# A change to a kernel

A Trainium2 kernel in raw Bass. Each change is traced through the code before it is run; then its result is given, and at the end why.

## The inputs

From the reference program:

~~~python
kernel_name = 'mk_conv_seq_d2_conv_nhwc768_r4_cd877f'
~~~

The reference program's inputs, by name, type and shape:

~~~text
x: float32 [8, 16, 16, 192]
L0_conv_qkv_w: float32 [192, 576]
L0_conv_qkv_b: float32 [576]
L0_conv_proj_w: float32 [192, 192]
L0_conv_proj_b: float32 [192]
L0_conv_rel_pos_h: float32 [27, 16]
L0_conv_rel_pos_w: float32 [27, 16]
L0_conv_norm1_w: float32 [192]
L0_conv_norm1_b: float32 [192]
L0_conv_norm2_w: float32 [192]
L0_conv_norm2_b: float32 [192]
L0_conv_fc1_w: float32 [192, 768]
L0_conv_fc1_b: float32 [768]
L0_conv_fc2_w: float32 [768, 192]
L0_conv_fc2_b: float32 [192]
L1_conv_wq: float32 [192, 576]
L1_conv_bq: float32 [576]
L1_conv_wk: float32 [192, 576]
L1_conv_bk: float32 [576]
L1_conv_wv: float32 [192, 576]
L1_conv_bv: float32 [576]
L1_conv_rel_pos_0: float32 [31, 48]
L1_conv_rel_pos_1: float32 [31, 48]
L1_conv_wo: float32 [576, 192]
L1_conv_bo: float32 [192]
L1_conv_ln1_scale: float32 [192]
L1_conv_ln1_offset: float32 [192]
L1_conv_ln2_scale: float32 [192]
L1_conv_ln2_offset: float32 [192]
L1_conv_w1: float32 [192, 768]
L1_conv_b1: float32 [768]
L1_conv_w2: float32 [768, 192]
L1_conv_b2: float32 [192]
~~~

## The kernel

This version passes the check below. Parts that the changes do not touch are left out, as marked.

~~~python
from contextlib import ExitStack
import numpy as np
import concourse.bass as bass
from concourse import mybir
F32 = mybir.dt.float32
F32R = mybir.dt.float32r
ALU = mybir.AluOpType
ACT = mybir.ActivationFunctionType
AX = mybir.AxisListType
P = 128
B, H, W, C = 8, 16, 16, 192
# ... lines 12 to 17 stand in the diff
HEADS = 12
WS = 14
D0 = C // HEADS
D1 = 48
GH0 = CH // D0
NPAIR = HEADS // 2
N0 = WS * WS
HT0 = N0 // 2
NREM = T - N0
# ... lines 27 to 35 left out
class Img:
    def __init__(self, pair, par):
        self.pair, self.par = pair, par
    def at(self, per, k):
        return self.pair * (2 * per) + (self.par * per + k)
# ... lines 41 to 46 left out
    def parity(self):
# ... lines 48 to 70 left out
def build(nc, a, out):
    with ExitStack() as ctx:
        def sb(name, shape, dt=F32):
            return ctx.enter_context(nc.sbuf_tensor(name, shape, dt))
# ... lines 75 to 77 left out
        def whole_and_low(name, shape):
            return lent(name, shape), sb(name + "_low", shape, F32R)
        def sem(name):
            return ctx.enter_context(nc.semaphore(name))
        bank = [ctx.enter_context(nc.psum_tensor(f"bank{i}", [P, 512], F32)) for i in range(8)]
        S_BANK, PT_BANK, O_BANK, G_BANK = bank[0:3], bank[3:5], bank[5], bank[6:8]
        Y_BANK = O_BANK
        x_all = sb("x_all", [P, B * NT, C])
        x_view = a["x"].rearrange("b (t r) w c -> (r w) (b t) c", t=NT)
        out_view = out.rearrange("b (t r) w c -> (r w) (b t) c", t=NT)
        ident = sb("ident", [P, P])
        early_sizes = {"KP0": HEADS * N0, "QR0_0": HEADS * RPAD, "QR0_1": HEADS * RPAD, "KR0_0": HEADS * NREM,
                       "KR0_1": HEADS * NREM, "V0_0": 2 * HEADS * 32, "V0_1": 2 * HEADS * 32,
# ... lines 91 to 98 stand in the diff
        def carve(rows, name, *shape):
            at = sum(list(early_sizes.values())[:list(early_sizes).index(name)])
            view = early[0:rows, at:at + early_sizes[name]]
            letters = "abc"[:len(shape)]
# ... lines 103 to 116 stand in the diff
        qb1 = sb("qb1", [CH, NPAIR])
        kb1 = sb("kb1", [CH, NPAIR])
        fc1b = [sb(f"fc1b{l}", [P, NM]) for l in range(2)]
        vb0 = sb("vb0", [P, 3])
        vb1 = sb("vb1", [P, NPAIR])
        obias = [sb(f"obias{l}", [P, C]) for l in range(2)]
        fc2b = [sb(f"fc2b{l}", [P, C]) for l in range(2)]
# ... lines 124 to 129 left out
        relw = [carve(CH, "relw_h0", WS, GH0, WS), carve(CH, "relw_w0", WS, GH0, WS)] + relw1
        fc1s = [(fc1w[l][:], high[f"fc1_{l}"][:], fc1_low[l][:]) for l in range(2)]
# ... lines 132 to 147 stand in the diff
        K1 = [sb(f"K_{i}", [K1ROWS, HEADS, T]) for i in range(2)]
        Q0, K0 = Q1, K1
        dense = [sb("dense_q", [CH, NPAIR, T]), sb("dense_k", [CH, NPAIR, T])]
        rel_dense = sb("rel_dense", [P, 3, T])
        QR0 = [carve(K1ROWS, f"QR0_{i}", HEADS, RPAD) for i in range(2)]
        KR0 = [carve(K1ROWS, f"KR0_{i}", HEADS, NREM) for i in range(2)]
        KP0 = carve(K1ROWS, "KP0", HEADS, N0)
        xr0 = sb("xr0", [CH, 2, NREM])
        xm0 = rel_dense[0:CH].rearrange("p g t -> p (g t)")[:, 0:2 * N0].rearrange("p (c t) -> p c t", c=2)
        V0 = [carve(HT0, f"V0_{i}", 2, HEADS, 32) for i in range(2)]
        VR0 = [carve(NREM, f"VR0_{i}", HEADS, 32) for i in range(2)]
# ... lines 159 to 165 left out
        AO0 = area[:, HEADS * 2 * N0 + NPAIR * P:HEADS * 2 * N0 + NPAIR * P + 3 * T].rearrange("p (q t) -> p q t", q=3)
        relnat = []
        for i, (n, rep, d) in enumerate(((27, GH0, D0), (27, GH0, D0), (31, 2, D1), (31, 2, D1))):
# ... lines 169 to 172 left out
        Pb = [sb(f"Pb{i}", [P, 2, T]) for i in range(3)]
        ld_x0 = sem("ld_x0")
        ld_x = sem("ld_x")
        ld_norm = sem("ld_norm")
# ... lines 177 to 186 stand in the diff
        zeroed_odd = sem("zeroed_odd")
        ld_rows1 = sem("ld_rows1")
# ... lines 189 to 201 left out
            return v[off:off + p * n].rearrange("(c p) -> p c", p=p)
        def bcast(v, n=P):
# ... lines 204 to 209 stand in the diff
        qkvb = a["L0_conv_qkv_b"]
        for_norm = [(ident[:], a["c_ident"])] + norm_loads(0, "L0_conv_norm1_w", "L0_conv_norm1_b")
# ... lines 212 to 214 left out
        first += [(qb0[:], col(qkvb, 2)), (kb0[:], col(qkvb, 2, C)),
                  (kpad0[:], qkvb[C:2 * C].rearrange("(h d) -> d h", d=D0))]
# ... lines 217 to 235 stand in the diff
                         a["L0_conv_proj_w"].rearrange("(q j d) n -> j d q n", j=4, d=D0)[j]))
            late.append((vb0[32 * j:32 * j + D0, :], qkvb[2 * C:].rearrange("(q j d) -> j d q", j=4, d=D0)[j]))
        for j in range(2):
            late.append((wo1[64 * j:64 * j + D1, :, :],
                         a["L1_conv_wo"].rearrange("(q j d) n -> j d q n", j=2, d=D1)[j]))
            late.append((vb1[64 * j:64 * j + D1, :], a["L1_conv_bv"].rearrange("(q j d) -> j d q", j=2, d=D1)[j]))
        def per_head(v):
            return v.unsqueeze(1).broadcast_to([v.shape[0], HEADS, v.shape[1]])
# ... lines 244 to 249 left out
        landed = {e: sem(f"landed_{e}") for e in ("pe", "dve", "pool", "sp")}
        def land(eng, name):
            eng.sem_inc(landed[name], 1)
        class Norm:
            def __init__(self, l, x_before):
# ... lines 255 to 258 left out
                self.xhat = sem(f"ln_xhat{l}")
            def dve_stats(self, eng, n):
# ... lines 261 to 264 left out
                eng.wait_ge(self.stats, n.at(2 * NT, NT))
                land(eng, "dve")
                for t in range(NT):
                    nc.vector.bn_aggr(lnag[:, t, :], lnst[:, t, :]).then_inc(self.stats, 1)
            def x(self, n, t):
                return x_all[:, bass.ds(n.at(NT, t), 1), :].rearrange("p a c -> p (a c)")
            def pool_rstd(self, eng, n):
                eng.wait_ge(self.stats, n.at(2 * NT, 2 * NT))
                land(eng, "pool")
                nc.gpsimd.tensor_scalar(lnve[:], lnag[:, :, 1], EPS, None, ALU.add).then_inc(self.eps, 1)
                eng.wait_ge(self.eps, n.at(1, 1))
                nc.gpsimd.tensor_tensor(lnrs[:], lnve[:], mhalf[:], ALU.pow).then_inc(self.rstd, 1)
            def dve_xhat(self, eng, n, transposed, per, k):
                eng.wait_ge(self.rstd, n.at(1, 1))
                if n.counts(per, k):
                    eng.wait_ge(transposed, n.at(per, k))
                for t in range(NT):
                    nc.vector.tensor_scalar(xhat[:, t, :], self.x(n, t), lnag[:, t, 0:1], lnrs[:, t:t + 1],
                                            ALU.subtract, ALU.mult).then_inc(self.xhat, 1)
        class Mlp:
            def __init__(self, l, func, x_sem, done, last):
                self.l, self.func, self.done, self.last = l, func, done, last
                self.norm = Norm(2 * l + 1, lambda n: (x_sem, n.at(1, 1)))
                self.xt = [sem(f"m{l}_xt{c}") for c in range(2)]
                self.xn = [sem(f"m{l}_xn{c}") for c in range(2)]
                self.xl = sem(f"m{l}_xl")
# ... lines 291 to 297 left out
            def act_weights(self, eng):
                whole, high, _ = fc1s[self.l]
                for half in (slice(0, MLP // 2), slice(MLP // 2, MLP)):
                    nc.scalar.copy(high[:, :, half], whole[:, :, half]).then_inc(self.whi, 1)
            def low_weights(self, eng, engine):
                whole, high, low = fc1s[self.l]
                for i, half in enumerate((slice(0, MLP // 2), slice(MLP // 2, MLP))):
                    eng.wait_ge(self.whi, i + 1)
                    engine.tensor_tensor(low[:, :, half], whole[:, :, half], high[:, :, half].bitcast(F32),
                                         ALU.subtract).then_inc(self.wlo, 1)
            def pe_norm(self, eng, n):
                for c in range(2):
                    if n.counts(2, 0):
# ... lines 311 to 325 stand in the diff
                eng.wait_ge(self.xt[1], n.at(1, 1))
# ... lines 327 to 349 stand in the diff
                    eng.wait_ge(self.h, n.at(NM, m + 1))
                    if n.counts(1, -1):
                        eng.wait_ge(self.y, n.at(1, -1))
                    nc.scalar.activation(hT[n.parity][:, m, :], self.hbank[(n.parity * NM + m) % 4][:, 0:T],
                                         self.func, bias=fc1b[self.l][:, m:m + 1]).then_inc(self.g, 1)
            def pe_down(self, eng, n):
                ybank = (O_BANK, S_BANK[2])[n.parity]
                eng.wait_ge(self.g, n.at(NM, NM))
                if n.counts(1, -1):
                    eng.wait_ge(self.done, n.at(1, -1))
# ... lines 360 to 364 left out
            def pool_back(self, eng, n):
                s, v = self.norm.x_before(n)
                eng.wait_ge(s, v)
                if n.counts(1, 0):
                    eng.wait_ge(self.done, n.at(1, 0))
                nc.gpsimd.tensor_tensor(xbias[:], x_all[:, bass.ds(n.at(NT, 0), NT), :],
                                        fc2b[self.l][:].unsqueeze(1).broadcast_to([P, NT, C]),
                                        ALU.add).then_inc(self.xb, 1)
            def dve_down(self, eng, n):
# ... lines 374 to 376 left out
                nc.vector.tensor_tensor(x_all[:, bass.ds(n.at(NT, 0), NT), :],
                                        ybank[:, 0:NT * C].rearrange("p (t c) -> p t c", t=NT), xbias[:],
                                        ALU.add).then_inc(self.done, 1)
            def start(self, eng, which, attention, part):
# ... lines 381 to 388 left out
                for b in range(2):
                    eng.wait_ge(attention.g_rdy[b], B * attention.G_USES[b])
# ... lines 391 to 458 left out
        class Attention:
            def __init__(self, l, x_before, done, units, pv_after):
# ... lines 461 to 481 left out
                self.g_rdy = [sem(s + "g0"), sem(s + "g1")]
# ... lines 483 to 490 left out
            def score_tiles(self, u):
                rows, cols, k = self.tiles(u)[0][0], self.tiles(u)[0][1], len(self.tiles(u))
# ... lines 493 to 498 left out
            def act_exp(self, eng, n, u):
# ... lines 500 to 503 left out
                rows, k, cols = sc.shape
# ... lines 505 to 508 left out
            def dve_norm(self, eng, n, u):
                rows, _, keep = self.tiles(u)[0]
# ... lines 511 to 514 left out
                for t in range(k):
                    nc.vector.tensor_scalar(Pb[u % 3][0:rows, t, 0:keep], Pb[u % 3][0:rows, t, 0:keep],
                                            rsum[0:rows, u % 3, t:t + 1], None, ALU.mult).then_inc(self.p_rdy, 1)
# ... lines 518 to 532 left out
            def g_free(self, eng, n, b, outs_before):
                if n.counts(self.G_OUTS[b], outs_before):
                    eng.wait_ge(self.g_out[b], n.at(self.G_OUTS[b], outs_before))
            def pe_transpose_x(self, eng, n):
                for c in range(2):
                    self.g_free(eng, n, c, 0)
                    for t in range(NT):
                        eng.wait_ge(self.norm.xhat, n.at(NT, t + 1))
                        mm = nc.tensor.transpose(G_BANK[c][0:CH, t * P:(t + 1) * P],
                                                 xhat[:, t, c * CH:(c + 1) * CH], ident[:])
                    mm.then_inc(self.g_rdy[c], 1)
            def act_xn(self, eng, n):
                eng.wait_ge(self.g_rdy[0], n.at(self.G_USES[0], 1))
# ... lines 546 to 559 stand in the diff
                    eng.wait_ge(self.g_out[b], n.at(self.G_OUTS[b], 1))
            def dve_stats(self, eng, n):
                self.norm.dve_stats(eng, n)
            def dve_xhat(self, eng, n):
                self.norm.dve_xhat(eng, n, self.g_rdy[1], self.G_USES[1], 1 - self.G_USES[1])
            def pool_xbias(self, eng, n):
                s, v = self.norm.x_before(n)
                eng.wait_ge(s, v)
                if n.counts(1, 0):
                    eng.wait_ge(self.done, n.at(1, 0))
                if isinstance(n.pair, int) and n.pair == 0:
                    eng.wait_ge(obias_done, 2)
                nc.gpsimd.tensor_tensor(xbias[:], x_all[:, bass.ds(n.at(NT, 0), NT), :],
                                        obias[self.l][:].unsqueeze(1).broadcast_to([P, NT, C]),
                                        ALU.add).then_inc(self.xb, 1)
            def dve_back(self, eng, n):
                eng.wait_ge(self.y, n.at(1, 1))
                eng.wait_ge(self.xb, n.at(1, 1))
                nc.vector.tensor_tensor(x_all[:, bass.ds(n.at(NT, 0), NT), :],
                                        Y_BANK[:, 0:NT * C].rearrange("p (t c) -> p t c", t=NT), xbias[:],
                                        ALU.add).then_inc(self.done, 1)
# ... lines 581 to 685 left out
        class Attention0(Attention):
# ... lines 687 to 731 left out
            def pe_values(self, eng, n, q):
# ... lines 733 to 735 left out
                if q == 0 and n.counts(1, 0):
                    eng.wait_ge(self.done, n.at(1, 0))
# ... lines 738 to 752 left out
            def act_ao(self, eng, n, q):
# ... lines 754 to 758 left out
                parts = ((ao[:, 0:WS, WS:W], N0, e), (ao[:, WS:H, 0:WS], N0 + e, e),
# ... lines 760 to 770 left out
            def pe_back(self, eng, n):
                eng.wait_ge(self.ao[0], n.at(9, 9))
                eng.wait_ge(self.ao[1], n.at(3, 3))
                if n.counts(1, 0):
                    eng.wait_ge(self.done, n.at(1, 0))
# ... lines 776 to 783 left out
            def act_xn(self, eng, n):
                eng.wait_ge(self.g_rdy[0], n.at(6, 1))
                for b in range(2):
                    if n.counts(self.G_USES[b], 0):
                        eng.wait_ge(self.g_rdy[b], n.at(self.G_USES[b], 0))
                nc.scalar.activation(*self.xn_views(0), ACT.Identity, scale=lnw[0][:, 0:1],
                                     bias=lnb[0][:, 0:1]).then_inc(self.xmain[0], 1)
                super().act_xn(eng, n)
            def dve_xn(self, eng, n):
                eng.wait_ge(self.g_rdy[1], n.at(5, 1))
                for b in range(2):
                    if n.counts(self.G_USES[b], 0):
                        eng.wait_ge(self.g_rdy[b], n.at(self.G_USES[b], 0))
                nc.vector.tensor_scalar(*self.xn_views(1), lnw[0][:, 1:2], lnb[0][:, 1:2],
                                        ALU.mult, ALU.add).then_inc(self.xmain[1], 1)
                super().dve_xn(eng, n)
            def pe_qk(self, eng, n, g):
                self.xn_ready(eng, n)
                for b in range(2):
# ... lines 803 to 809 stand in the diff
                if g == 0:
                    if n.counts(16 * 2 * GH0, 0):
                        eng.wait_ge(self.scat, n.at(16 * 2 * GH0, 0))
                    if n.counts(6, 0):
                        eng.wait_ge(self.g_rdy[0], n.at(6, 0))
                nc.scalar.activation(self.qd[:, g, :], G_BANK[0][0:CH, 0:T], ACT.Identity,
                                     bias=qb0[:, g:g + 1]).then_inc(self.g_out[0], 1)
            def dve_k(self, eng, n, g):
                eng.wait_ge(self.g_rdy[1], n.at(5, 2 + g))
# ... lines 819 to 821 left out
                nc.vector.tensor_scalar(self.kd[:, g, :], G_BANK[1][0:CH, 0:T], kb0[:, g:g + 1], D0 ** -0.5,
                                        ALU.add, ALU.mult).then_inc(self.g_out[1], 1)
            def pe_v(self, eng, n):
                for t in range(2):
# ... lines 826 to 830 left out
                    mm.then_inc(self.g_rdy[t], 1)
                self.g_free(eng, n, 0, 5)
                eng.wait_ge(self.xgath, n.at(3, 3))
# ... lines 834 to 836 left out
                mm.then_inc(self.g_rdy[0], 1)
            def act_v(self, eng, n):
                eng.wait_ge(self.g_rdy[0], n.at(6, 5))
# ... lines 840 to 843 left out
                eng.wait_ge(self.g_rdy[0], n.at(6, 6))
                nc.scalar.copy(VR0[n.parity][:, :, 0:D0], G_BANK[0][0:NREM, 0:C].rearrange("p (h d) -> p h d", d=D0))\
                  .then_inc(self.g_out[0], 1)
            def dve_v(self, eng, n):
                eng.wait_ge(self.g_rdy[1], n.at(5, 5))
# ... lines 849 to 853 left out
            def pe_rel(self, eng, n, b):
# ... lines 855 to 864 left out
                mm.then_inc(self.g_rdy[b], 1)
            def dve_rel(self, eng, n):
                eng.wait_ge(self.g_rdy[1], n.at(5, 4))
# ... lines 868 to 870 left out
                nc.vector.tensor_copy(self.reld[0].rearrange("p g (r c) -> p g r c", c=W),
                                      G_BANK[1][0:m, :].rearrange("p (r g c) -> p g r c", g=2, c=W)).then_inc(self.g_out[1], 1)
            def act_rel(self, eng, n):
                eng.wait_ge(self.g_rdy[0], n.at(6, 4))
# ... lines 875 to 877 left out
                nc.scalar.copy(self.reld[1].rearrange("p g (r c) -> p g r c", c=W),
                               G_BANK[0][0:m, :].rearrange("p (c g r) -> p g r c", g=2, r=H)).then_inc(self.g_out[0], 1)
            def scatter_rel(self, eng, p, heads):
                for h in heads:
# ... lines 882 to 888 stand in the diff
                    land(eng, "sp")
                    eng.wait_ge(self.g_out[1], n.at(5, 3))
                    land(eng, "sp")
                    if n.counts(self.NU, -self.NU):
                        eng.wait_ge(self.s_rdy, n.at(self.NU, -self.NU))
                    land(eng, "sp")
                    if n.counts(6, -6):
                        eng.wait_ge(self.gath, n.at(6, -6))
                    land(eng, "sp")
                    for h in range(GH0):
                        for src, dst in ((self.qd, Q0), (self.kd, K0)):
                            eng.dma_start(dst[p][0:D0, h:HEADS:GH0, :], src[h * D0:(h + 1) * D0, :, :]).then_inc(self.scat, 16)
                    eng.wait_ge(self.g_out[1], n.at(5, 4))
                    land(eng, "sp")
                    eng.wait_ge(self.g_out[0], n.at(6, 4))
                    land(eng, "sp")
                    self.scatter_rel(eng, p, range(GH0 // 2) if n.index0() else range(GH0))
# ... lines 906 to 911 stand in the diff
            def pool_front(self, eng, n):
                p, e = n.parity, EDGE * WS
                self.xn_ready(eng, n)
                if n.counts(6, 0):
                    eng.wait_ge(self.g_rdy[0], n.at(6, 0))
                land(eng, "pool")
                cuts = ((0, e, slice(0, WS), slice(WS, W)), (e, 2 * e, slice(WS, H), slice(0, WS)),
                        (2 * e, NREM, slice(WS, H), slice(WS, W)))
                def gather(dst, src, semaphore):
                    v = src.rearrange("p h (r c) -> p h r c", c=W)
# ... lines 922 to 928 stand in the diff
                land(eng, "pool")
                gather(KR0[p][0:D0], K0[p][0:D0], self.gath)
                eng.wait_ge(self.relscat, n.at(16 * 2 * GH0, 16 * 2 * GH0))
                land(eng, "pool")
                gather(QR0[p][0:K0ROWS], Q0[p][0:K0ROWS], self.gath)
            def setup(self):
# ... lines 935 to 938 left out
                self.xgath = sem("a0_xgather")
# ... lines 940 to 945 left out
        class Attention1(Attention):
# ... lines 947 to 974 left out
            def pe_values(self, eng, n, q):
# ... lines 976 to 978 left out
                if q == 0 and n.counts(1, 0):
                    eng.wait_ge(self.done, n.at(1, 0))
# ... lines 981 to 987 left out
            def act_ao(self, eng, n, q):
# ... lines 989 to 991 left out
                nc.scalar.copy(AO1[:, q, :], O_BANK[:, 0:T]).then_inc(self.ao[0], 1)
            def dve_ao(self, eng, n, q):
                pass
            def pe_back(self, eng, n):
                eng.wait_ge(self.ao[0], n.at(NPAIR, NPAIR))
                if n.counts(1, 0):
                    eng.wait_ge(self.done, n.at(1, 0))
                for t in range(NT):
                    for q in range(NPAIR):
                        mm = nc.tensor.matmul(Y_BANK[:, t * C:(t + 1) * C], AO1[:, q, t * P:(t + 1) * P],
                                              wo1[:, q, :], start=(q == 0), stop=(q == NPAIR - 1))
                mm.then_inc(self.y, 1)
            def act_xn(self, eng, n):
                eng.wait_ge(self.g_rdy[0], n.at(10, 1))
                for b in range(2):
# ... lines 1007 to 1013 stand in the diff
                for b in range(2):
# ... lines 1015 to 1034 stand in the diff
                if g == 0:
                    if n.counts(64, 0):
                        eng.wait_ge(self.scat, n.at(64, 0))
                    if n.counts(10, 0):
                        eng.wait_ge(self.g_rdy[1], n.at(10, 0))
                nc.scalar.activation(self.qd[:, g, :], G_BANK[0][0:CH, 0:T], ACT.Identity,
                                     bias=qb1[:, g:g + 1]).then_inc(self.g_out[0], 1)
            def dve_k(self, eng, n, g):
                eng.wait_ge(self.g_rdy[1], n.at(10, 2 + g))
# ... lines 1044 to 1046 left out
                nc.vector.tensor_scalar(self.kd[:, g, :], G_BANK[1][0:CH, 0:T], kb1[:, g:g + 1], D1 ** -0.5,
                                        ALU.add, ALU.mult).then_inc(self.g_out[1], 1)
            def pe_v(self, eng, n, t):
# ... lines 1050 to 1060 stand in the diff
                        G_BANK[b][:, 0:HEADS * D1 // 2].rearrange("p (h d) -> p h d", d=D1))
            def act_v(self, eng, n, t):
                eng.wait_ge(self.g_rdy[0], n.at(10, 9 + t))
# ... lines 1064 to 1066 left out
            def dve_v(self, eng, n, t):
                eng.wait_ge(self.g_rdy[1], n.at(10, 9 + t))
# ... lines 1069 to 1071 left out
            def pe_rel(self, eng, n):
                eng.wait_ge(self.g_out[0], n.at(11, 7))
                for b in range(2):
# ... lines 1075 to 1083 left out
                    mm.then_inc(self.g_rdy[b], 1)
            def rel_views(self, b, s):
                rows = slice(64 * s, 64 * s + 64)
                src = G_BANK[b][rows, 0:8 * 48]
                dst = self.reld[rows, :, :].rearrange("p g (r c) -> p g r c", c=W)
# ... lines 1089 to 1091 left out
            def act_rel(self, eng, n):
                eng.wait_ge(self.g_rdy[0], n.at(10, 8))
# ... lines 1094 to 1098 left out
            def dve_rel(self, eng, n):
                eng.wait_ge(self.g_rdy[1], n.at(10, 8))
# ... lines 1101 to 1105 left out
            def sp(self, eng):
                def image(n):
                    p = n.parity
                    if n.counts(self.NU, -self.NU):
                        eng.wait_ge(self.s_rdy, n.at(self.NU, -self.NU))
                    land(eng, "sp")
                    eng.wait_ge(self.g_out[0], n.at(11, 7))
                    land(eng, "sp")
                    for j in range(2):
                        eng.dma_start(Q1[p][0:D1, j:HEADS:2, :], self.qd[D1 * j:D1 * (j + 1), :, :]).then_inc(self.scat, 16)
                    eng.wait_ge(self.g_out[1], n.at(11, 7))
                    land(eng, "sp")
                    for j in range(2):
                        eng.dma_start(K1[p][0:D1, j:HEADS:2, :], self.kd[D1 * j:D1 * (j + 1), :, :]).then_inc(self.scat, 16)
                    for b in range(2):
                        eng.wait_ge(self.g_out[b], n.at(11, 9))
                        land(eng, "sp")
                    self.scatter_rel(eng, n, (0, 1))
                image(Img(0, 0))
                image(Img(0, 1))
                for pair in range(1, B // 2):
                    image(Img(pair, 0))
                    image(Img(pair, 1))
# ... lines 1129 to 1143 left out
            def start(self, eng, which, mlp, part):
# ... lines 1145 to 1154 left out
                else:
                    eng.wait_ge(mlp.h, NM * B)
                    (self.act_xn if which == "act" else self.dve_xn)(eng, n)
            def setup(self):
# ... lines 1159 to 1161 left out
                self.xl = sem("a1_xl")
# ... lines 1163 to 1171 left out
        a0 = Attention0(0, lambda n: (ld_x0 if n.index0() else ld_x, 16), xdone[0], L0_UNITS, {6 * q + 5: [q] for q in range(3)})
# ... lines 1173 to 1216 left out
        def dve_meanwhile(dve):
# ... lines 1218 to 1221 left out
            for l, (v, k) in enumerate(((vb0, 3), (vb1, NPAIR))):
                nc.vector.tensor_copy(vbc[l], v[:].unsqueeze(2).broadcast_to([P, k, P])).then_inc(prep_dve, 1)
            nc.vector.tensor_scalar(KP0[0:D0], kpad0[:].unsqueeze(2).broadcast_to([D0, HEADS, N0]), D0 ** -0.5, None,
                                    ALU.mult).then_inc(kpad_done, 1)
# ... lines 1226 to 1233 left out
        def act_weights1(act, n):
            if weights_at(n) is not None:
                whole, high, _ = attention1_weights[weights_at(n)]
                nc.scalar.copy(high, whole).then_inc(w1_high, 1)
        def pool_weights1(pool, n):
            if weights_at(n) is not None:
                whole, high, low = attention1_weights[weights_at(n)]
                pool.wait_ge(w1_high, weights_at(n) + 1)
                nc.gpsimd.tensor_tensor(low, whole, high.bitcast(F32), ALU.subtract).then_inc(w1_low, 1)
# ... lines 1243 to 1248 left out
        def _(sp):
            sp.dma_start(x_all[:, 0:NT, :], x_view[:, 0:NT, :]).then_inc(ld_x0, 16)
            for dst, src in for_norm:
                sp.dma_start(dst, src).then_inc(ld_norm, 16)
            for dst, src in first:
                sp.dma_start(dst, src).then_inc(ld_first, 16)
            sp.dma_start(x_all[:, NT:, :], x_view[:, NT:, :]).then_inc(ld_x, 16)
            sp.wait_ge(zeroed, len(zero_weights))
            sp.wait_ge(zeroed_even, 2)
            for dst, src in late:
                sp.dma_start(dst, src).then_inc(ld_zeroed, 16)
            def load_later():
                sp.wait_ge(zeroed_odd, 2)
                for dst, src in late_odd:
                    sp.dma_start(dst, src).then_inc(ld_odd, 16)
# ... lines 1264 to 1270 stand in the diff
            a1.sp(sp)
            for n in range(B):
                sp.wait_ge(xdone[3], n + 1)
                sp.dma_start(out_view[:, bass.ds(n * NT, NT), :], x_all[:, bass.ds(n * NT, NT), :]).then_inc(out_done, 16)
            sp.wait_ge(out_done, 16 * B)
# ... lines 1276 to 1281 stand in the diff
            for z in zero_pad:
                nc.gpsimd.memset(z, 0.0).then_inc(zeroed_pad, 1)
            pool.wait_ge(prep_pool, 1)
            def tables(pool):
                pool.wait_ge(zeroed_pad, 2)
                pool.wait_ge(zeroed_even, 2)
                for dst, src in first_rows:
                    pool.dma_start(dst, src).then_inc(ld_const, 16)
                pool.wait_ge(a0.norm.xhat, NT)
# ... lines 1291 to 1296 left out
                    instruction.then_inc(relw_w0_done, 1)
                pool.wait_ge(ld_const, 16 * len(first_rows))
# ... lines 1299 to 1304 stand in the diff
                nc.gpsimd.memset(v[:, :, :, D1:64], 0.0).then_inc(prep_pool, 1)
            a1.run_pool(pool, following=lambda e: m1.norm.pool_rstd(e, Img(0, 0)), started=True,
# ... lines 1307 to 1310 left out
        def _(pe):
            pe.wait_ge(ld_norm, 16 * len(for_norm))
            def tables(pe):
                pe.wait_ge(ld_first, 16 * len(first))
                table_products(0)
# ... lines 1316 to 1321 stand in the diff
            pe.wait_ge(ld_rows1, 16 * len(rows1))
            def v_space(pe):
# ... lines 1324 to 1329 left out
        def _(act):
            for dst, src in rest:
                act.dma_start(dst, src).then_inc(ld_w, 16)
# ... lines 1333 to 1335 left out
            def scatter_first(act):
                act.wait_ge(a0.g_out[0], 4)
                act.wait_ge(a0.g_out[1], 4)
                a0.scatter_rel(act, 0, range(GH0 // 2, GH0))
# ... lines 1340 to 1345 stand in the diff
            m0.run(act, "act", act_weights1, following=lambda e, part: a1.start(e, "act", m0, part))
            a1.run(act, "act", m1.act_weights, started=True, following=lambda e, part: m1.start(e, "act", a1, part))
            stage_start(act, 3)
            m1.run(act, "act")
        @block.vector
        def _(dve):
            nc.vector.memset(K1[0][:], 0.0).then_inc(zeroed_even, 1)
            dve.wait_ge(ld_norm, 16 * len(for_norm))
            def tables(dve):
                dve.wait_ge(ld_first, 16 * len(first))
                dve.wait_ge(prep_pe, 2)
                for i in (0, 1):
                    nc.vector.tensor_copy(reltab[i][:], tab_bank[0:CH, 32 * i:32 * i + 27]).then_inc(prep_dve, 1)
                dve.wait_ge(prep_dve, 2)
                for instruction in spread(nc.vector, 0):
                    instruction.then_inc(relw_h0_done, 1)
# ... lines 1362 to 1368 stand in the diff
            stage_start(dve, 1)
            m0.run(dve, "dve", dve_tables1, following=lambda e, part: a1.start(e, "dve", m0, part))
# ... lines 1371 to 1373 left out
def shape_constants():
# ... lines 1375 to 1377 left out
    c["c_blk1"] = ch[:, None] // D1 == np.arange(2)
# ... lines 1379 to 1382 left out
    parts = [grid[:WS, WS:].ravel(), grid[WS:, :WS].ravel(), grid[WS:, WS:].ravel()]
# ... lines 1384 to 1406 left out
~~~

## The check

Each version is built for the chip and then run in the instruction-level simulator with its race detector on. The run must end, and the outputs must be finite and agree with the reference within bounds. A version can fail by a data race, a semaphore race, a deadlock, NaN or inf, wrong values, a read of memory that it has not written, or a refusal by the build. The simulator fills memory that was never written with NaN and refuses most reads of bytes that still belong to an earlier tile. The race detector takes semaphore waits and drains, with what follows from them, as order. Queue order serves between TensorE's matmuls and transposes, except in the row-tile case below; on another engine it does not order a compute instruction's write after an earlier compute instruction's read, whatever the distance. It also counts as data races, when nothing orders them, two engines on one PSUM bank and 32-partition quadrant, reads included; two matmuls from different row tiles of one tiling mode into one bank and quadrant; and two Pool instructions in which different Q7 cores both read or both write the same 16 partitions, the cores being counted from each operand's start partition. A wait on an engine's compute instruction covers its earlier compute instructions. Most reads of SBUF or PSUM bytes last written under another tensor's name are refused, padding included.

## Change 1, to the kernel above

~~~diff
--- before.py
+++ after.py
@@ -12,6 +12,7 @@
 T = H * W
 NT = T // P
 CH = C // 2
+CB = C - P
 MLP = 4 * C
 NM = MLP // P
 EPS = 1e-5
@@ -91,8 +92,8 @@
                        "VR0_0": HEADS * 32, "VR0_1": HEADS * 32,
                        "relw_h0": WS * GH0 * WS, "relw_w0": WS * GH0 * WS}
         early = lent("early", [P, sum(early_sizes.values())])
-        late_shapes = {"fc1_0": (CH, 2, MLP), "fc1_1": (CH, 2, MLP),
-                       "wq1": (CH, 2, HEADS * D1), "wk1": (CH, 2, HEADS * D1), "wv1": (CH, 2, HEADS * D1)}
+        late_shapes = {"fc1_0": (P, 2, MLP), "fc1_1": (P, 2, MLP),
+                       "wq1": (P, 2, HEADS * D1), "wk1": (P, 2, HEADS * D1), "wv1": (P, 2, HEADS * D1)}
         high = {name: sb(f"{name}_high", list(shape), F32R) for name, shape in late_shapes.items()}
         relw1 = [sb("relw_h1", [CH, H, 2, H]), sb("relw_w1", [CH, W, 2, W])]
         sb("early_rest", [P, sum(early_sizes.values()) - sum(s_[1] * s_[2] for s_ in late_shapes.values()) - 2 * H * 2 * H])
@@ -103,14 +104,14 @@
             return view.rearrange(f"p ({' '.join(letters)}) -> p {' '.join(letters)}", **dict(zip(letters, shape)))
         wqkv0 = sb("wqkv0", [CH, 2, 3 * C])
         wproj0 = sb("wproj0", [P, 3, C])
-        fc1w, fc1_low = zip(*(whole_and_low(f"fc1w{l}", [CH, 2, MLP]) for l in range(2)))
+        fc1w, fc1_low = zip(*(whole_and_low(f"fc1w{l}", [P, 2, MLP]) for l in range(2)))
         fc2w = [sb(f"fc2w{l}", [P, NM, C]) for l in range(2)]
-        wq1, wq1_low = whole_and_low("wq1", [CH, 2, HEADS * D1])
-        wk1, wk1_low = whole_and_low("wk1", [CH, 2, HEADS * D1])
-        wv1, wv1_low = whole_and_low("wv1", [CH, 2, HEADS * D1])
+        wq1, wq1_low = whole_and_low("wq1", [P, 2, HEADS * D1])
+        wk1, wk1_low = whole_and_low("wk1", [P, 2, HEADS * D1])
+        wv1, wv1_low = whole_and_low("wv1", [P, 2, HEADS * D1])
         wo1 = sb("wo1", [P, NPAIR, C])
-        lnw = [sb(f"lnw{i}", [CH, 2]) for i in range(4)]
-        lnb = [sb(f"lnb{i}", [CH, 2]) for i in range(4)]
+        lnw = [sb(f"lnw{i}", [P if i else CH, 2]) for i in range(4)]
+        lnb = [sb(f"lnb{i}", [P if i else CH, 2]) for i in range(4)]
         qb0 = sb("qb0", [CH, 2])
         kb0 = sb("kb0", [CH, 2])
         kpad0 = sb("kpad0", [D0, HEADS])
@@ -132,16 +133,29 @@
         wq1s = (wq1[:], high["wq1"][:], wq1_low[:])
         wk1s = (wk1[:], high["wk1"][:], wk1_low[:])
         wv1s = (wv1[:], high["wv1"][:], wv1_low[:])
-        def three(a_parts, b_parts):
-            return (a_parts[1], b_parts[1]), (a_parts[1], b_parts[2]), (a_parts[2], b_parts[1])
+        def five(w, w_cols, x, x_cols):
+            _, wh, wl = w
+            _, xh, xl = x
+            half = slice(0, CB)
+            return ((wh[:, 0, w_cols], xh[:, 0, x_cols]), (wh[:, 0, w_cols], xl[:, 0, x_cols]),
+                    (wl[:, 0, w_cols], xh[:, 0, x_cols]), (wh[:, 1, w_cols], xl[:, 1, x_cols]),
+                    (wl[half, 1, w_cols], xl[half, 1, x_cols]))
+        def transpose_halves(t):
+            cols = slice(t * P, (t + 1) * P)
+            return ((G_BANK[0][:, cols], xhat[:, t, 0:P]),),                 ((G_BANK[1][:, cols], xhat[:, t, P:C].unsqueeze(1).broadcast_to([P, 2, CB])),)
+        def low_parts(done):
+            nc.vector.tensor_tensor(xnL[:, 0, :], xnT[:, 0, :], xnH[:, 0, :].bitcast(F32), ALU.subtract).then_inc(done, 1)
+            nc.vector.scalar_tensor_tensor(xnL[:, 1, :], xnH[:, 1, :].bitcast(F32), low_rows[:, 0:1], xnT[:, 1, :],
+                                           ALU.mult, ALU.add).then_inc(done, 1)
         lnst = sb("lnst", [P, NT, 6])
         lnag = sb("lnag", [P, NT, 2])
         lnve = sb("lnve", [P, NT])
         lnrs = sb("lnrs", [P, NT])
         mhalf = sb("mhalf", [P, NT])
         xhat = sb("xhat", [P, NT, C])
-        xnT, xnL = whole_and_low("xnT", [CH, 2, T])
-        xnH = sb("xnH", [CH, 2, T], F32R)
+        xnT, xnL = whole_and_low("xnT", [P, 2, T])
+        xnH = sb("xnH", [P, 2, T], F32R)
+        low_rows = sb("low_rows", [P, 1])
         xns = (xnT[:], xnH[:], xnL[:])
         xbias = sb("xbias", [P, NT, C])
         Q1 = [sb(f"Q_{i}", [K1ROWS, HEADS, T]) for i in range(2)]
@@ -177,10 +191,12 @@
         ld_first = sem("ld_first")
         ld_w = sem("ld_w")
         ld_later = sem("ld_later")
+        ld_chunked = sem("ld_chunked")
         ld_zeroed = sem("ld_zeroed")
         ld_odd = sem("ld_odd")
         ld_const = sem("ld_const")
         zeroed = sem("zeroed")
+        low_rows_set = sem("low_rows_set")
         zeroed_pad = sem("zeroed_pad")
         zeroed_v = sem("zeroed_v")
         zeroed_even = sem("zeroed_even")
@@ -204,6 +220,10 @@
             return v.partition_broadcast(n)
         def norm_loads(i, w_, b_):
             return [(lnw[i][:], col(a[w_], 2)), (lnb[i][:], col(a[b_], 2))]
+        def chunks(dst, src):
+            return [(dst[:, 0], src[0:P]), (dst[0:CB, 1], src[P:C]), (dst[CB:P, 1], src[P:C])]
+        def norm_chunks(i, w_, b_):
+            return chunks(lnw[i], a[w_]) + chunks(lnb[i], a[b_])
         def table_loads(i, name):
             r_, rep, d = relnat[i].shape
             return [(relnat[i], a[name].unsqueeze(1).broadcast_to([r_, rep, d]))]
@@ -217,19 +237,16 @@
         rest = [(flip[:], a["c_flip31"]), (blk1[:], a["c_blk1"])]
         rest += table_loads(2, "L1_conv_rel_pos_0") + table_loads(3, "L1_conv_rel_pos_1")
         rest += [(obias[0][:], bcast(a["L0_conv_proj_b"])), (obias[1][:], bcast(a["L1_conv_bo"]))]
-        later = [(fc1w[0][:], a["L0_conv_fc1_w"].rearrange("(c p) n -> p c n", p=CH)),
-                 (fc2w[0][:], a["L0_conv_fc2_w"].rearrange("(m p) n -> p m n", p=P)),
-                 (wq1[:], a["L1_conv_wq"].rearrange("(c p) n -> p c n", p=CH)),
-                 (wk1[:], a["L1_conv_wk"].rearrange("(c p) n -> p c n", p=CH)),
-                 (wv1[:], a["L1_conv_wv"].rearrange("(c p) n -> p c n", p=CH)),
-                 (fc1w[1][:], a["L1_conv_w1"].rearrange("(c p) n -> p c n", p=CH)),
+        later = [(fc2w[0][:], a["L0_conv_fc2_w"].rearrange("(m p) n -> p m n", p=P)),
                  (fc2w[1][:], a["L1_conv_w2"].rearrange("(m p) n -> p m n", p=P)),
                  (qb1[:], col(a["L1_conv_bq"], NPAIR)), (kb1[:], col(a["L1_conv_bk"], NPAIR)),
                  (fc1b[0][:], col(a["L0_conv_fc1_b"], NM, p=P)), (fc1b[1][:], col(a["L1_conv_b1"], NM, p=P)),
                  (fc2b[0][:], bcast(a["L0_conv_fc2_b"])), (fc2b[1][:], bcast(a["L1_conv_b2"]))]
-        later += norm_loads(1, "L0_conv_norm2_w", "L0_conv_norm2_b")
-        later += norm_loads(2, "L1_conv_ln1_scale", "L1_conv_ln1_offset")
-        later += norm_loads(3, "L1_conv_ln2_scale", "L1_conv_ln2_offset")
+        chunked = chunks(fc1w[0], a["L0_conv_fc1_w"]) + norm_chunks(1, "L0_conv_norm2_w", "L0_conv_norm2_b")
+        chunked += chunks(wq1, a["L1_conv_wq"]) + chunks(wk1, a["L1_conv_wk"]) + chunks(wv1, a["L1_conv_wv"])
+        chunked += chunks(fc1w[1], a["L1_conv_w1"])
+        chunked += norm_chunks(2, "L1_conv_ln1_scale", "L1_conv_ln1_offset")
+        chunked += norm_chunks(3, "L1_conv_ln2_scale", "L1_conv_ln2_offset")
         late = []
         for j in range(4):
             late.append((wproj0[32 * j:32 * j + D0, :, :],
@@ -311,15 +328,15 @@
                         eng.wait_ge(self.xn[c], n.at(2, 0))
                     for t in range(NT):
                         eng.wait_ge(self.norm.xhat, n.at(NT, t + 1))
-                        mm = nc.tensor.transpose(G_BANK[c][0:CH, t * P:(t + 1) * P],
-                                                 xhat[:, t, c * CH:(c + 1) * CH], ident[:])
+                        for dst, src in transpose_halves(t)[c]:
+                            mm = nc.tensor.transpose(dst, src, ident[:])
                     mm.then_inc(self.xt[c], 1)
             def act_norm(self, eng, n):
                 eng.wait_ge(self.xt[0], n.at(1, 1))
                 if n.counts(NM, 0):
                     eng.wait_ge(self.h, n.at(NM, 0))
                 for dst in (xnT, xnH):
-                    nc.scalar.activation(dst[:, 0, :], G_BANK[0][0:CH, 0:T], ACT.Identity,
+                    nc.scalar.activation(dst[:, 0, :], G_BANK[0][:, 0:T], ACT.Identity,
                                          scale=lnw[2 * self.l + 1][:, 0:1], bias=lnb[2 * self.l + 1][:, 0:1])\
                       .then_inc(self.xn[0], 1)
             def dve_norm(self, eng, n):
@@ -327,23 +344,21 @@
                 if n.counts(NM, 0):
                     eng.wait_ge(self.h, n.at(NM, 0))
                 for dst in (xnT, xnH):
-                    nc.vector.tensor_scalar(dst[:, 1, :], G_BANK[1][0:CH, 0:T], lnw[2 * self.l + 1][:, 1:2],
+                    nc.vector.tensor_scalar(dst[:, 1, :], G_BANK[1][:, 0:T], lnw[2 * self.l + 1][:, 1:2],
                                             lnb[2 * self.l + 1][:, 1:2], ALU.mult, ALU.add).then_inc(self.xn[1], 1)
                 for c in range(2):
                     eng.wait_ge(self.xn[c], n.at(2, 2))
-                nc.vector.tensor_tensor(xns[2], xns[0], xns[1].bitcast(F32), ALU.subtract).then_inc(self.xl, 1)
+                low_parts(self.xl)
             def pe_up(self, eng, n):
-                eng.wait_ge(self.xl, n.at(1, 1))
+                eng.wait_ge(self.xl, n.at(2, 2))
                 for m in range(NM):
                     if isinstance(n.pair, int) and n.pair == 0 and m % (NM // 2) == 0:
                         eng.wait_ge(self.wlo, 1 + m // (NM // 2))
                     if n.counts(NM, m - 3):
                         eng.wait_ge(self.g, n.at(NM, m - 3))
-                    for c in range(2):
-                        for i, (w, x) in enumerate(three(fc1s[self.l], xns)):
-                            mm = nc.tensor.matmul(self.hbank[(n.parity * NM + m) % 4][:, 0:T],
-                                                  w[:, c, m * P:(m + 1) * P], x[:, c, :],
-                                                  start=(c == 0 and i == 0), stop=(c == 1 and i == 2))
+                    for i, (w, x) in enumerate(five(fc1s[self.l], slice(m * P, (m + 1) * P), xns, slice(0, T))):
+                        mm = nc.tensor.matmul(self.hbank[(n.parity * NM + m) % 4][:, 0:T], w, x,
+                                              start=(i == 0), stop=(i == 4))
                     mm.then_inc(self.h, 1)
             def act_up(self, eng, n):
                 for m in range(NM):
@@ -546,14 +561,14 @@
                 for b in range(2):
                     if n.counts(self.G_USES[b], 0):
                         eng.wait_ge(self.g_rdy[b], n.at(self.G_USES[b], 0))
-                nc.scalar.activation(xnT[:, 0, :], G_BANK[0][0:CH, 0:T], ACT.Identity,
+                nc.scalar.activation(xnT[0:CH, 0, :], G_BANK[0][0:CH, 0:T], ACT.Identity,
                                      scale=lnw[2 * self.l][:, 0:1], bias=lnb[2 * self.l][:, 0:1]).then_inc(self.g_out[0], 1)
             def dve_xn(self, eng, n):
                 eng.wait_ge(self.g_rdy[1], n.at(self.G_USES[1], 1))
                 for b in range(2):
                     if n.counts(self.G_USES[b], 0):
                         eng.wait_ge(self.g_rdy[b], n.at(self.G_USES[b], 0))
-                nc.vector.tensor_scalar(xnT[:, 1, :], G_BANK[1][0:CH, 0:T], lnw[2 * self.l][:, 1:2],
+                nc.vector.tensor_scalar(xnT[0:CH, 1, :], G_BANK[1][0:CH, 0:T], lnw[2 * self.l][:, 1:2],
                                         lnb[2 * self.l][:, 1:2], ALU.mult, ALU.add).then_inc(self.g_out[1], 1)
             def xn_ready(self, eng, n):
                 for b in range(2):
@@ -803,7 +818,7 @@
                     self.g_free(eng, n, b, 1 + g)
                     for c in range(2):
                         mm = nc.tensor.matmul(G_BANK[b][0:CH, 0:T], wqkv0[:, c, b * C + g * CH:b * C + (g + 1) * CH],
-                                              xnT[:, c, :], start=(c == 0), stop=(c == 1))
+                                              xnT[0:CH, c, :], start=(c == 0), stop=(c == 1))
                     mm.then_inc(self.g_rdy[b], 1)
             def act_q(self, eng, n, g):
                 eng.wait_ge(self.g_rdy[0], n.at(6, 2 + g))
@@ -882,7 +897,7 @@
                     for i in range(2):
                         eng.dma_start(Q0[p][D0 + i * WS:D0 + (i + 1) * WS, h:HEADS:GH0, :],
                                       self.reld[i][h * WS:(h + 1) * WS, :, :]).then_inc(self.relscat, 16)
-            def sp(self, eng, after_first):
+            def sp(self, eng, after_first, after_second):
                 def image(n):
                     p = n.parity
                     eng.wait_ge(self.g_out[0], n.at(6, 3))
@@ -906,6 +921,7 @@
                 image(Img(0, 0))
                 after_first()
                 image(Img(0, 1))
+                after_second()
                 for pair in range(1, B // 2):
                     image(Img(pair, 0))
                     image(Img(pair, 1))
@@ -922,7 +938,7 @@
                     for lo, hi, r, c in cuts:
                         nc.gpsimd.tensor_copy(dst[:, :, lo:hi].rearrange("p h (r c) -> p h r c", c=c.stop - c.start),
                                               v[:, :, r, c]).then_inc(semaphore, 1)
-                gather(xr0[:, :, :], xnT[:, :, :], self.xgath)
+                gather(xr0[:, :, :], xnT[0:CH, :, :], self.xgath)
                 eng.wait_ge(self.scat, n.at(16 * 2 * GH0, 16 * 2 * GH0))
                 if n.counts(self.NU, -self.NU):
                     eng.wait_ge(self.s_rdy, n.at(self.NU, -self.NU))
@@ -1007,7 +1023,7 @@
                     if n.counts(10, 0):
                         eng.wait_ge(self.g_rdy[b], n.at(10, 0))
                 for dst, done in ((xnT, self.x_whole[0]), (xnH, self.g_out[0])):
-                    nc.scalar.activation(dst[:, 0, :], G_BANK[0][0:CH, 0:T], ACT.Identity,
+                    nc.scalar.activation(dst[:, 0, :], G_BANK[0][:, 0:T], ACT.Identity,
                                          scale=lnw[2][:, 0:1], bias=lnb[2][:, 0:1]).then_inc(done, 1)
             def dve_xn(self, eng, n):
                 eng.wait_ge(self.g_rdy[1], n.at(10, 1))
@@ -1015,20 +1031,26 @@
                     if n.counts(10, 0):
                         eng.wait_ge(self.g_rdy[b], n.at(10, 0))
                 for dst, done in ((xnT, self.x_whole[1]), (xnH, self.g_out[1])):
-                    nc.vector.tensor_scalar(dst[:, 1, :], G_BANK[1][0:CH, 0:T], lnw[2][:, 1:2], lnb[2][:, 1:2],
+                    nc.vector.tensor_scalar(dst[:, 1, :], G_BANK[1][:, 0:T], lnw[2][:, 1:2], lnb[2][:, 1:2],
                                             ALU.mult, ALU.add).then_inc(done, 1)
                 for c in range(2):
                     eng.wait_ge(self.x_whole[c], n.at(1, 1))
                     eng.wait_ge(self.g_out[c], n.at(11, 1))
-                nc.vector.tensor_tensor(xns[2], xns[0], xns[1].bitcast(F32), ALU.subtract).then_inc(self.xl, 1)
+                low_parts(self.xl)
+            def pe_transpose_x(self, eng, n):
+                for c in range(2):
+                    self.g_free(eng, n, c, 0)
+                    for t in range(NT):
+                        eng.wait_ge(self.norm.xhat, n.at(NT, t + 1))
+                        for dst, src in transpose_halves(t)[c]:
+                            mm = nc.tensor.transpose(dst, src, ident[:])
+                    mm.then_inc(self.g_rdy[c], 1)
             def pe_qk(self, eng, n, g):
-                eng.wait_ge(self.xl, n.at(1, 1))
+                eng.wait_ge(self.xl, n.at(2, 2))
                 for b, w_parts in enumerate((wq1s, wk1s)):
                     self.g_free(eng, n, b, 1 + g)
-                    for c in range(2):
-                        for i, (w, x) in enumerate(three(w_parts, xns)):
-                            mm = nc.tensor.matmul(G_BANK[b][0:CH, 0:T], w[:, c, g * CH:(g + 1) * CH], x[:, c, :],
-                                                  start=(c == 0 and i == 0), stop=(c == 1 and i == 2))
+                    for i, (w, x) in enumerate(five(w_parts, slice(g * CH, (g + 1) * CH), xns, slice(0, T))):
+                        mm = nc.tensor.matmul(G_BANK[b][0:CH, 0:T], w, x, start=(i == 0), stop=(i == 4))
                     mm.then_inc(self.g_rdy[b], 1)
             def act_q(self, eng, n, g):
                 eng.wait_ge(self.g_rdy[0], n.at(10, 2 + g))
@@ -1050,11 +1072,8 @@
                 half = HEADS * D1 // 2
                 for b in range(2):
                     self.g_free(eng, n, b, 9 + t)
-                    for c in range(2):
-                        for i, (x, w) in enumerate(three(xns, wv1s)):
-                            mm = nc.tensor.matmul(G_BANK[b][:, 0:half], x[:, c, t * P:(t + 1) * P],
-                                                  w[:, c, b * half:(b + 1) * half],
-                                                  start=(c == 0 and i == 0), stop=(c == 1 and i == 2))
+                    for i, (w, x) in enumerate(five(wv1s, slice(b * half, (b + 1) * half), xns, slice(t * P, (t + 1) * P))):
+                        mm = nc.tensor.matmul(G_BANK[b][:, 0:half], x, w, start=(i == 0), stop=(i == 4))
                     mm.then_inc(self.g_rdy[b], 1)
             def v_views(self, n, t, b):
                 return (V1[n.parity][:, t, b * NPAIR:(b + 1) * NPAIR, 0:D1],
@@ -1264,7 +1283,10 @@
                 for dst, src in later:
                     sp.dma_start(dst, src).then_inc(ld_later, 16)
                 sp.wait_ge(ld_odd, 16 * len(late_odd))
-            a0.sp(sp, load_later)
+            def load_chunked():
+                for dst, src in chunked:
+                    sp.dma_start(dst, src).then_inc(ld_chunked, 16)
+            a0.sp(sp, load_later, load_chunked)
             stage_start(sp, 1)
             for dst, src in rows1:
                 sp.dma_start(dst, src).then_inc(ld_rows1, 16)
@@ -1276,6 +1298,8 @@
         @block.gpsimd
         def _(pool):
             nc.gpsimd.memset(mhalf[:], -0.5).then_inc(prep_pool, 1)
+            nc.gpsimd.memset(low_rows[0:CB], 0.0).then_inc(low_rows_set, 1)
+            nc.gpsimd.memset(low_rows[CB:P], -1.0).then_inc(low_rows_set, 1)
             nc.gpsimd.memset(Q1[0][:], 0.0).then_inc(zeroed_even, 1)
             for z in zero_weights:
                 nc.gpsimd.memset(z[:], 0.0).then_inc(zeroed, 1)
@@ -1299,6 +1323,7 @@
             a0.run_pool(pool, following=lambda e: m0.norm.pool_rstd(e, Img(0, 0)), before_front=tables)
             stage_start(pool, 1)
             pool.wait_ge(ld_later, 16 * len(later))
+            pool.wait_ge(ld_chunked, 16 * len(chunked))
             m0.run_pool(pool, pool_weights1, lambda e: a1.norm.pool_rstd(e, Img(0, 0)))
             stage_start(pool, 2)
             for v in V1:
@@ -1316,6 +1341,7 @@
             a0.run(pe, "pe", pe_meanwhile, {2: tables}, following=lambda e, part: m0.start(e, "pe", a0, part))
             stage_start(pe, 1)
             pe.wait_ge(ld_later, 16 * len(later))
+            pe.wait_ge(ld_chunked, 16 * len(chunked))
             m0.run(pe, "pe", following=lambda e, part: a1.start(e, "pe", m0, part))
             pe.wait_ge(relw_done, H + W)
             pe.wait_ge(w1_low, 3)
@@ -1340,6 +1366,7 @@
                 act.wait_ge(zeroed_v, 4)
             def start_mlp0(act, part):
                 act.wait_ge(ld_later, 16 * len(later))
+                act.wait_ge(ld_chunked, 16 * len(chunked))
                 m0.start(act, "act", a0, part)
             a0.run(act, "act", between={2: loaded, 7: scatter_first}, following=start_mlp0)
             stage_start(act, 1)
@@ -1362,7 +1389,9 @@
             def zeros_there(dve):
                 dve.wait_ge(zeroed_v, 4)
             def start_mlp0(dve, part):
+                dve.wait_ge(low_rows_set, 2)
                 dve.wait_ge(ld_later, 16 * len(later))
+                dve.wait_ge(ld_chunked, 16 * len(chunked))
                 m0.start(dve, "dve", a0, part)
             a0.run(dve, "dve", dve_meanwhile, {2: tables, 6: zeros_there},
                    following=start_mlp0)
~~~

### Trace

1. The diff, hunk by hunk.
- `CB = C - P` = 64.
- `late_shapes`, `fc1w`, `wq1`, `wk1`, `wv1`, `xnT`/`xnL`, `xnH` and `lnw`/`lnb` 1 to 3 grow from 96 to 128 rows, with free sizes kept.
- `three` (six matmuls over two chunks) becomes `five`; `transpose_halves`, `low_parts` and `low_rows [P, 1]` are new.
- New semaphores are `ld_chunked` and `low_rows_set`.
- The loads of `fc1w`, `wq1`, `wk1`, `wv1` and of norms 1 to 3 move from `later` to `chunked`, issued by SP after `image(Img(0, 1))`.
- `pe_norm`, `act_norm`, `dve_norm` and `pe_up`, with their Attention1 counterparts, take 128 rows; `xl` counts 2 per image.
- Attention0 reads and writes `xnT[0:CH]`.
- Pool gains two memsets of `low_rows`; Pool, PE, ACT and DVE gain `ld_chunked` waits; DVE waits for `low_rows_set` 2.

2. Is the arithmetic of `five` complete? Chunk 0 holds channels 0 to 127 and gets wh·xh, wh·xl, wl·xh. Chunk 1 holds channels 128 to 191 twice, in rows 0 to 63 and again in rows 64 to 127. `low_parts` computes `xnH * low_rows + xnT`. Rows 0 to 63 have factor 0, so xnL is x rounded to F32R, which is xh. Rows 64 to 127 have factor -1, so xnL is x - xh. `wh[:, 1] x xl[:, 1]` then sums wh·xh and wh·xl, and `wl[0:64, 1] x xl[0:64, 1]` gives wl·xh. The same six contributions arrive in five matmuls.

3. Are the start and stop flags right? i = 0 starts and i = 4 stops. Both operands of the fifth have K = 64 from partition 0, and the output is the same bank region. The other four have K = 128, which is a different tiling mode, so no two row tiles of one mode meet in a bank. In `pe_v` the pair is swapped at the call: `x` stationary [K, 128], `w` moving [K, 288]. The shapes agree.

4. Are all the new rows written before they are read? `chunks` writes `dst[:, 0]` from source rows 0:128, then `dst[0:64, 1]` and `dst[64:128, 1]` from 128:192. Every weight row is filled, and each lnw and lnb column too. ACT writes `high` over all 128 rows in both halves, and `low` is written over `[:, :, half]` likewise. For `xnT`, G_BANK[0] holds 128 transposed channels. G_BANK[1] gets the doubled 64 columns through `unsqueeze(1).broadcast_to([P, 2, CB])`, so 2 x 64 = 128 output partitions. The tuple of `transpose_halves(t)` indexes as [0] and [1], each with one pair. Whether the builder's transpose takes a three-dimensional input is not printed, so no verdict rests on it.

5. Do the DMA counts meet the waits? `chunked` has 3 + 6 + 9 + 3 + 6 + 6 = 33 entries, giving 528, and every wait is `16 * len(chunked)`. All wait for the total, so no partial value is used. SP issues them after the second image of a0, while the ACT and DVE waits stand in `start_mlp0`, which is passed to `a0.run` as `following`. SP's later images of a0 depend on a0's work alone, so no cycle appears. PE's early `m0.start` transposes xhat with `ident`; its weights are guarded in `pe_up` by `wlo`, which rises only after ACT's copy behind the `ld_chunked` wait.

6. `xl`: `low_parts` increments twice; `pe_up` and `pe_qk` wait for `n.at(2, 2)`. Image 0: 2. Image 3: 8. Image 7: 16. The first instruction writes `xnL[:, 0]`, the second `xnL[:, 1]`, which are disjoint. Their inputs are behind the `xn` waits at 2 (or `x_whole` and `g_out`). The next write of xnT waits for `h` at(NM, 0) or `g_rdy` at(10, 0), both raised by PE after its reads of xnL.

7. Is quadrant 3 of G_BANK now contested? `pe_norm` waits for `xn[c]` at(2, 0), two evacuations of the previous image, and the new `pe_transpose_x` keeps `g_free(eng, n, c, 0)`. The waits are by bank, hence cover all four quadrants. The first-image handover in `start` is left out.

8. Attention0: `xnT[0:CH, c, :]` meets `wqkv0` with 96 rows; `lnw[0]` stays at 96 rows; `xr0` is [CH, 2, NREM] and its source is `xnT[0:CH]`. Shapes agree. Space grows by the one `low_rows` tensor, since the row counts do not change bytes per partition.

9. The new Pool instructions and their neighbours, in order:
`nc.gpsimd.memset(mhalf[:], -0.5)` writes partitions 0 to 127 from start 0, so core 4 writes 64 to 79, up to core 7 on 112 to 127.
`memset(low_rows[0:CB], 0.0)` has start 0, so cores 0 to 3 write partitions 0 to 63.
`memset(low_rows[CB:P], -1.0)` has start 64. With the cores counted from the operand's start partition, core 0 writes 64 to 79, core 1 80 to 95, core 2 96 to 111, core 3 112 to 127.
`memset(Q1[0][:], 0.0)` has start 0, then the `zero_weights` memsets, among which 128-row tensors are likely, but that list is not printed.

10. Does anything order the third against the first? `pool.wait_ge(prep_pool, 1)` stands only after all the opening memsets. Between the `mhalf` memset and `low_rows[CB:P]` there is no wait and no drain. The Trainium skill's GPSIMD engine reference says consecutive Pool instructions are not a barrier between Q7 cores, and that a core starts its share of the next instruction when its own share is done. So core 4 may still be writing partitions 64 to 79 for `mhalf` while core 0 writes the same partitions for `low_rows`. The bytes differ, but the check names the same 16 partitions written by different cores, reads against reads included, so it is not limited to the same bytes. The printed Pool operations of the version before start at partition 0, so this pattern is new.

11. Does the DVE wait help? `dve.wait_ge(low_rows_set, 2)` orders the reader in `low_parts` after both memsets. It orders nothing between Pool's own instructions.

12. Weighing. Values, counts, shapes and cross-engine waits close. The one open place is `memset(low_rows[CB:P], -1.0)`, between full-height Pool memsets with no wait. It is at the very start of the kernel and comes on every schedule. The forecast is a data race reported among the first Pool instructions; the doubt is whether the detector needs the same bytes as well as the same partitions.

Verdict before the run: it fails with a data race (chance of passing: 36 in 100).

### Result

The version was refused by the build.

~~~text
AssertionError: matmul: the stationary operand (lhsT) lowers to [[384, 128], [0, 2], [1, 64]], which must be a [K, M] pattern with exactly one free dimension (got 3 dims including the partition dim); slice or rearrange lhsT so its free dims merge (the compiler back end: "RHS AP can only have one free dimension")
  line 630, in step: following(eng, part)
  line 1341, in <lambda>: a0.run(pe, "pe", pe_meanwhile, {2: tables}, following=lambda e, part: m0.start(e, "pe", a0, part))
  line 399, in start: self.pe_norm(eng, Img(0, 0))
  line 332, in pe_norm: mm = nc.tensor.transpose(dst, src, ident[:])
~~~

## Why change 1 failed

Another version passed the same check. Against the failing version (the hunks that bear on the fault; 2 others are left out):

~~~diff
--- before.py
+++ after.py
@@ -142,7 +142,7 @@
                     (wl[half, 1, w_cols], xl[half, 1, x_cols]))
         def transpose_halves(t):
             cols = slice(t * P, (t + 1) * P)
-            return ((G_BANK[0][:, cols], xhat[:, t, 0:P]),),                 ((G_BANK[1][:, cols], xhat[:, t, P:C].unsqueeze(1).broadcast_to([P, 2, CB])),)
+            return (G_BANK[0][:, cols], xhat[:, t, 0:P]), (G_BANK[1][:, cols], xhat[:, t, P:2 * P])
         def low_parts(done):
             nc.vector.tensor_tensor(xnL[:, 0, :], xnT[:, 0, :], xnH[:, 0, :].bitcast(F32), ALU.subtract).then_inc(done, 1)
             nc.vector.scalar_tensor_tensor(xnL[:, 1, :], xnH[:, 1, :].bitcast(F32), low_rows[:, 0:1], xnT[:, 1, :],
@@ -152,7 +152,7 @@
         lnve = sb("lnve", [P, NT])
         lnrs = sb("lnrs", [P, NT])
         mhalf = sb("mhalf", [P, NT])
-        xhat = sb("xhat", [P, NT, C])
+        xhat = sb("xhat", [P, NT, 2 * P])
         xnT, xnL = whole_and_low("xnT", [P, 2, T])
         xnH = sb("xnH", [P, 2, T], F32R)
         low_rows = sb("low_rows", [P, 1])
@@ -296,8 +296,16 @@
                 if n.counts(per, k):
                     eng.wait_ge(transposed, n.at(per, k))
                 for t in range(NT):
-                    nc.vector.tensor_scalar(xhat[:, t, :], self.x(n, t), lnag[:, t, 0:1], lnrs[:, t:t + 1],
-                                            ALU.subtract, ALU.mult).then_inc(self.xhat, 1)
+                    if self.l == 0:
+                        parts = ((xhat[:, t, 0:C], self.x(n, t)),)
+                    else:
+                        parts = ((xhat[:, t, 0:P], self.x(n, t)[:, 0:P]),
+                                 (xhat[:, t, P:].rearrange("p (a c) -> p a c", a=2),
+                                  self.x(n, t)[:, P:].unsqueeze(1).broadcast_to([P, 2, CB])))
+                    for dst, src in parts:
+                        norm = nc.vector.tensor_scalar(dst, src, lnag[:, t, 0:1], lnrs[:, t:t + 1],
+                                                       ALU.subtract, ALU.mult)
+                    norm.then_inc(self.xhat, 1)
         class Mlp:
             def __init__(self, l, func, x_sem, done, last):
                 self.l, self.func, self.done, self.last = l, func, done, last
@@ -328,8 +336,7 @@
                         eng.wait_ge(self.xn[c], n.at(2, 0))
                     for t in range(NT):
                         eng.wait_ge(self.norm.xhat, n.at(NT, t + 1))
-                        for dst, src in transpose_halves(t)[c]:
-                            mm = nc.tensor.transpose(dst, src, ident[:])
+                        mm = nc.tensor.transpose(*transpose_halves(t)[c], ident[:])
                     mm.then_inc(self.xt[c], 1)
             def act_norm(self, eng, n):
                 eng.wait_ge(self.xt[0], n.at(1, 1))
@@ -1042,8 +1049,7 @@
                     self.g_free(eng, n, c, 0)
                     for t in range(NT):
                         eng.wait_ge(self.norm.xhat, n.at(NT, t + 1))
-                        for dst, src in transpose_halves(t)[c]:
-                            mm = nc.tensor.transpose(dst, src, ident[:])
+                        mm = nc.tensor.transpose(*transpose_halves(t)[c], ident[:])
                     mm.then_inc(self.g_rdy[c], 1)
             def pe_qk(self, eng, n, g):
                 eng.wait_ge(self.xl, n.at(2, 2))
~~~

The builder refuses the second transpose of `transpose_halves`. In `pe_norm`, `nc.tensor.transpose(dst, src, ident[:])` passes `src` as the stationary operand. For c = 1, `src` is `xhat[:, t, P:C].unsqueeze(1).broadcast_to([P, 2, CB])`.

With `xhat` of shape `[P, NT, C]`, one partition row is 2 x 192 = 384 elements. The view therefore lowers to `[[384, 128], [0, 2], [1, 64]]`. A step-0 dimension of count 2 over a step-1 dimension of count 64 cannot merge into one run of 128. The rule comes from the message: the stationary operand must be [K, M] "with exactly one free dimension". The c = 0 source, `xhat[:, t, 0:P]`, has one and is accepted. The call is met while PE's stream is built, in `self.pe_norm(eng, Img(0, 0))`.

The passing version stores the doubled columns. `xhat` becomes `[P, NT, 2 * P]`, and for norms other than 0 VectorE writes `xhat[:, t, P:]` from the broadcast source. PE then reads `xhat[:, t, P:2 * P]`, 128 adjacent elements. `pe_norm` and the new `pe_transpose_x` both use the flat operand. This is a cure: PE gets the same values in a legal shape.

On a chip. The build refuses this version, so no program exists and nothing reaches a chip.

The trace in hindsight. Step 4 reached the place: it quoted `unsqueeze(1).broadcast_to([P, 2, CB])` and counted 2 x 64 = 128 output partitions. It then set aside whether a transpose takes a three-dimensional input. Only the element count was checked. Writing the pattern out from `xhat = sb("xhat", [P, NT, C])` gives `[[384, 128], [0, 2], [1, 64]]`, two free dimensions that do not merge. No other printed PE operand is a broadcast; the slices in `five` each leave one free dimension.

Step 12 said that shapes close and called the Pool memset "The one open place"; step 4 had left a shape open, and that shape was the fault. It also ranked a race first, though a refusal by the build comes before any race can be reported.

Steps 9 to 11 name a separate hazard, the partitions shared by the `mhalf` memset and `low_rows[CB:P]` on different Q7 cores with no wait between. It was not run. The passing version met the same check, which counts that pattern as a race, so it should not have it; the hunks that would show how are not printed.

To carry over. When a change feeds a TensorE transpose or matmul a new view, write out the stationary operand as [step, count] pairs: a broadcast step of 0 before a contiguous run leaves two free dimensions, which this builder refuses.
